# A change to a kernel

A Trainium2 kernel in raw Bass. Each change is traced through the code before it is run; then its result is given, and at the end why.

## The inputs

From the reference program:

~~~python
kernel_name = 'mk_macaron_d1_jaxref_r8_874bb7'
~~~

The reference program's inputs, by name, type and shape:

~~~text
L0_attn_x: float32 [4, 512, 128]
L0_attn_attn_W: float32 [128, 256]
L0_attn_attn_b: float32 [256]
L0_attn_freq_W: float32 [256, 64]
L0_attn_freq_b: float32 [64]
L0_attn_out_W: float32 [128, 128]
L0_attn_out_b: float32 [128]
L0_attn_proj_W: float32 [128, 128]
L0_attn_proj_b: float32 [128]
L0_attn_identity: float32 [128]
L0_ffn_norm_weight: float32 [128]
L0_ffn_router_w: float32 [8, 128]
L0_ffn_router_b: float32 [8]
L0_ffn_fc1_w: float32 [8, 512, 128]
L0_ffn_fc1_b: float32 [8, 512]
L0_ffn_fc2_w: float32 [8, 128, 512]
L0_ffn_fc2_b: float32 [8, 128]
~~~

## The kernel

This version passes the check below. Parts that the changes do not touch are left out, as marked.

~~~python
from contextlib import ExitStack
import numpy as np
import concourse.bass as bass
from concourse import mybir
BATCHES, SEQ, C = 4, 512, 128
P = 128
TOKENS = BATCHES * SEQ
TILES = TOKENS // P
TPB = SEQ // P
EXPERTS, FF = 8, 512
CAP = TOKENS // EXPERTS
FT = FF // P
CT = CAP // P
NF = 64
STEPS = (SEQ - 1).bit_length()
PAD = SEQ // 2
ROW = C + EXPERTS
BLOB = FF + FT * C + FT
LN_EPS, RMS_EPS, MM_EPS, GATE_EPS = 1e-5, 1e-5, 1e-6, 1e-9
PER_TURN = float(1.0 / (2.0 * np.pi))
ROUND = 1.5 * 2.0**23
TWO_PI = 6.283185
DIGITS = 8
SHIFTS = [26, 22, 18, 14, 10, 6, 2, 0]
SEGS = P // EXPERTS
ALU = mybir.AluOpType
ACT = mybir.ActivationFunctionType
F32 = mybir.dt.float32
BF16 = mybir.dt.bfloat16
I32 = mybir.dt.int32
U32 = mybir.dt.uint32
X = mybir.AxisListType.X
CF = {}
for _name, _width in (("ident", P), ("below", P), ("same", P), ("tile_of", TILES), ("slot", CAP), ("part", CT),
                      ("half", CT), ("parity", 2), ("third", 3), ("quarter", P), ("base", 2)):
    CF[_name] = (sum(w for _, w in CF.values()), _width)
CF_WIDTH = sum(w for _, w in CF.values())
def constant_tables():
    f = np.zeros((P, CF_WIDTH), np.float32)
    at = {k: slice(o, o + w) for k, (o, w) in CF.items()}
    p = np.arange(P)
    e, g = p // SEGS, p % SEGS
    f[:, at["ident"]] = np.eye(P)
    f[:, at["below"]] = (e[:, None] == e[None]) & (g[:, None] < g[None])
    f[:, at["same"]] = e[:, None] == e[None]
    f[:, at["tile_of"]] = g[:, None] == np.arange(TILES)[None]
    f[:, at["slot"]] = np.arange(CAP)[None]
    f[:, at["part"]] = p[:, None] + P * np.arange(CT)[None]
    f[:, at["half"]] = f[:, at["part"]] + 0.5
    f[:, at["parity"]] = (e % 2)[:, None] == np.arange(2)[None]
    f[:, at["third"]] = p[:, None] == np.arange(3)[None]
    f[:, at["quarter"]] = (np.arange(P) >= NF)[None] * 0.25
    f[:, at["base"]] = (g * P)[:, None] * f[:, at["parity"]]
    i = np.zeros((P, 2 * DIGITS), np.int32)
    for d, s in enumerate(SHIFTS):
        i[:, d] = g << s
        i[:, DIGITS + d] = s
    i[:, DIGITS - 1] = np.where(g < 4, g, 0x40000000)
    return f, i
class Chain:
    def __init__(self, eng, sem):
        self.eng, self.sem, self.n, self.base = eng, sem, 0, 0
    def mark(self, ins):
        ins.then_inc(self.sem, 1)
        self.n += 1
    def wait(self):
        self.eng.wait_ge(self.sem, self.base + self.n)
    def link(self, ins):
        self.mark(ins)
        self.wait()
def build(nc, x, attn_w, attn_b, freq_w, freq_b, out_w, out_b, proj_w, proj_b, identity,
          norm_w, router_wt, router_b, blob, fc2_b, const_f, const_i, out):
    ctx = ExitStack()
    with ctx:
        def sb(name, shape, dt=F32):
            return ctx.enter_context(nc.sbuf_tensor(name, shape, dt))
        def sem(name):
            return ctx.enter_context(nc.semaphore(name))
        rows_dram = [nc.dram_tensor(f"rows{k}", [TOKENS, ROW], F32, kind="Internal").ap() for k in range(2)]
        acc_dram = [nc.dram_tensor(f"acc{k}", [TOKENS, C], F32, kind="Internal").ap() for k in range(2)]
        cf = sb("cf", [P, CF_WIDTH])
        ci = sb("ci", [P, 2 * DIGITS], I32)
        def at_const(name):
            return CF[name][0], CF[name][0] + CF[name][1]
        def const(name):
            return cf[:, slice(*at_const(name))]
        ident = const("ident")
        xres = sb("xres", [P, TILES, C])
        normed = sb("normed", [P, TILES, ROW])
        stats = sb("stats", [P, TILES, 6])
        mv = sb("mv", [P, TILES, 2])
        newton = sb("newton", [P, 3, TILES])
        newton_b = sb("newton_b", [P, TILES])
        shift_by = sb("shift_by", [P, TILES])
        norm_col = sb("norm_col", [P, 1])
        router_sb = sb("router_sb", [P, EXPERTS])
        router_bias = sb("router_bias", [P, EXPERTS])
        normed_t = sb("normed_t", [P, 2, SEQ])
        logits = sb("logits", [P, TILES, EXPERTS])
        expd = sb("expd", [P, TILES, EXPERTS])
        tok_max = sb("tok_max", [P, TILES])
        tok_sum = sb("tok_sum", [P, TILES])
        tok_rec = sb("tok_rec", [P, TILES])
        prob_et = sb("prob_et", [P, EXPERTS, TILES])
        prob_wide = sb("prob_wide", [P, TILES, EXPERTS, SEGS])
        prefix = sb("prefix", [P, 1], I32)
        cand = sb("cand", [P, 1], I32)
        digit = sb("digit", [P, 1], I32)
        passing = sb("passing", [P, 1])
        enough = sb("enough", [P, 1], BF16)
        compared = sb("compared", [P, TOKENS], BF16)
        prob_t = sb("prob_t", [P, P])
        above = sb("above", [P, P])
        equal = sb("equal", [P, P])
        equal_rank = sb("equal_rank", [P, P])
        picked_eq = sb("picked_eq", [P, P])
        picked = sb("picked", [P, P])
        rank = sb("rank", [P, P])
        ranks_bf = sb("ranks_bf", [P, 2, P], BF16)
        tile_cnt = sb("tile_cnt", [P, 3])
        allowed = sb("allowed", [P, 1])
        picked_end = sb("picked_end", [P, 1])
        own = sb("own", [P, CAP])
        owner = sb("owner", [P, CAP], BF16)
        gates_t = sb("gates_t", [P, P])
        same_bf = sb("same_bf", [P, P], BF16)
        before = sb("before", [P, EXPERTS * CT, P], BF16)
# ... lines 128 to 141 left out
        zeros = sb("zeros", [P, TPB * C])
# ... lines 143 to 164 left out
        quad = ctx.enter_context(nc.psum_tensor("quad", [P, 4, SEQ], F32))
        bank = [ctx.enter_context(nc.psum_tensor(f"bank{i}", [P, SEQ], F32)) for i in range(4)]
        s_const = sem("s_const")
        s_x = [sem(f"s_x{b}") for b in range(BATCHES)]
        s_wts = sem("s_wts")
        s_zeros = sem("s_zeros")
        s_fc2_bias = sem("s_fc2_bias")
        s_expert = [sem(f"s_expert{e}") for e in range(EXPERTS)]
        s_pool = sem("s_pool")
        s_setup = sem("s_setup")
        s_attn_setup = sem("s_attn_setup")
        s_out = sem("s_out")
        s_dve = sem("s_dve")
        ffn = []
        for k in range(2):
            f = {}
            for n in ("normed", "normed_act", "shift", "norm_ps", "norm_t", "logit", "centred", "exp", "prob",
                      "prob_et", "prob_ps", "prob_t", "wide", "cand_ps", "enough", "digit_ps", "cnt", "cnt_ps",
                      "pcnt", "pcnt_ps", "owner", "rank_ps", "token_act", "token", "gates", "gsum_ps", "rows",
                      "take_ps", "take_t", "hid_ps", "hid", "y_ps", "y", "acc", "res",
                      *(f"taken{e}" for e in range(EXPERTS)),
                      *(f"back{b}" for b in range(BATCHES))):
                f[n] = sem(f"s{k}_{n}")
            ffn.append(f)
        a_shift = sem("a_shift")
        a_normed = sem("a_normed")
        a_normed_act = sem("a_normed_act")
        a_norm_ps = sem("a_norm_ps")
        a_norm_t = sem("a_norm_t")
        a_qv_ps = sem("a_qv_ps")
        a_qv = sem("a_qv")
        a_f = sem("a_f")
        a_turns = sem("a_turns")
        a_frac = sem("a_frac")
        a_waves = sem("a_waves")
        a_z = sem("a_z")
        a_qtok = sem("a_qtok")
        a_qt = sem("a_qt")
        a_q = sem("a_q")
        a_gated = sem("a_gated")
        a_proj = sem("a_proj")
        a_res = sem("a_res")
        block = ctx.enter_context(nc.Block())
        x_tiles = x.rearrange("b (t p) c -> p (b t) c", p=P)
        out_tiles = out.rearrange("b (t p) c -> p (b t) c", p=P)
        blob_e = blob.rearrange("(e p) n -> e p n", p=P)
        @block.sync
        def _(sp):
            for b in range(BATCHES):
                tiles = slice(b * TPB, (b + 1) * TPB)
                sp.dma_start(xres[:, tiles, :], x_tiles[:, tiles, :]).then_inc(s_x[b], 16)
            sp.dma_start(cf[:, :], const_f).then_inc(s_const, 16)
            sp.dma_start(ci[:, :], const_i).then_inc(s_const, 16)
            sp.dma_start(norm_col[:, :], norm_w.rearrange("(p a) -> p a", a=1)).then_inc(s_const, 16)
            sp.dma_start(router_sb[:, :], router_wt).then_inc(s_const, 16)
            sp.dma_start(router_bias[:, :], router_b.rearrange("(a e) -> a e", a=1).to_broadcast([P, EXPERTS]))\
              .then_inc(s_const, 16)
            sp.dma_start(attn_w_sb[:, :], attn_w).then_inc(s_wts, 16)
            sp.dma_start(attn_b_sb[:, :], attn_b).then_inc(s_wts, 16)
            sp.dma_start(freq_in[:, :, :], freq_w.rearrange("(h p) n -> p h n", p=P)).then_inc(s_wts, 16)
            sp.dma_start(out_w_sb[:, :], out_w).then_inc(s_wts, 16)
            sp.dma_start(proj_w_sb[:, :], proj_w).then_inc(s_wts, 16)
            sp.dma_start(ident_col[:, :], identity.rearrange("(p a) -> p a", a=1)).then_inc(s_wts, 16)
            for half in range(2):
                sp.dma_start(rows3[:, 0, half * NF:(half + 1) * NF],
                             freq_b.rearrange("(a n) -> a n", a=1).to_broadcast([3, NF])).then_inc(s_wts, 16)
            for n, b in enumerate((out_b, proj_b)):
                sp.dma_start(rows3[:, 1 + n, :], b.rearrange("(a n) -> a n", a=1).to_broadcast([3, C]))\
                  .then_inc(s_wts, 16)
            for k in range(2):
                f = ffn[k]
                sp.wait_ge(f["prob"], 1)
                sp.dma_start(rows_dram[k].rearrange("(t p) n -> p t n", p=P), normed[:, :, :]).then_inc(f["rows"], 16)
                if k == 0:
                    sp.dma_start(fc2_bias[:, :, :].rearrange("p e c -> p (e c)"),
                                 fc2_b.rearrange("(a e) c -> a (e c)", a=1).to_broadcast([P, EXPERTS * C]))\
                      .then_inc(s_fc2_bias, 16)
                    for e in range(EXPERTS):
                        sp.dma_start(weights[:, e, :], blob_e[e, :, :]).then_inc(s_expert[e], 16)
                sp.wait_ge(f["acc"], 16 * BATCHES + 32 * EXPERTS)
                for b in range(BATCHES):
                    tiles = slice(b * TPB, (b + 1) * TPB)
                    sp.dma_start(acc_sb[:, tiles, :], acc_dram[k].rearrange("(t p) c -> p t c", p=P)[:, tiles, :])\
                      .then_inc(f[f"back{b}"], 16)
            for b in range(BATCHES):
                tiles = slice(b * TPB, (b + 1) * TPB)
                sp.wait_ge(ffn[1]["res"], b + 1)
                sp.dma_start(out_tiles[:, tiles, :], xres[:, tiles, :]).then_inc(s_out, 16)
            sp.wait_ge(s_out, 16 * BATCHES)
        def attention_setup(chain):
            g = nc.gpsimd
            chain.eng.wait_ge(s_const, 16 * 5)
            chain.eng.wait_ge(s_wts, 16 * 10)
            g.tensor_copy(q[:, :, 0:PAD], ident_col[:, :].rearrange("p (a b) -> p a b", a=1)
                          .to_broadcast([P, BATCHES, PAD])).then_inc(s_attn_setup, 1)
            for d in range(2):
                g.tensor_scalar(freq_sb[:, :, d, :], freq_in[:, :, :], PER_TURN, None, ALU.mult)\
# ... lines 262 to 277 left out
        def _(pool):
            chain = Chain(pool, s_pool)
            nc.gpsimd.memset(zeros[:, :], 0.0).then_inc(s_zeros, 1)
            nc.gpsimd.memset(ones3[:, :], 1.0).then_inc(s_setup, 1)
            pool.wait_ge(s_zeros, 1)
            for k in range(2):
                for b in range(BATCHES):
                    pool.dma_start(acc_dram[k].rearrange("(p t) c -> p (t c)", p=P)[:, b * TPB * C:(b + 1) * TPB * C],
                                   zeros[:, :]).then_inc(ffn[k]["acc"], 16)
            attention_setup(chain)
            def gather(f, k, e):
                pool.wait_ge(f["token"], e // 2 + 1)
                for c in range(CT):
                    n = e * CT + c
                    nc.gpsimd.indirect_dma_start(
                        out=taken[:, e, c, :], out_offset=None, in_=rows_dram[k],
                        in_offset=bass.IndirectOffsetOnAxis(ap=token_i[:, n:n + 1], axis=0))\
                      .then_inc(f[f"taken{e}"], 16)
            def scatter(f, k, e):
                pool.wait_ge(f["acc"], 16 * BATCHES + 32 * e)
                pool.wait_ge(f["y"], e + 1)
                for c in range(CT):
                    n = e * CT + c
                    nc.gpsimd.indirect_dma_start(
                        out=acc_dram[k], out_offset=bass.IndirectOffsetOnAxis(ap=token_i[:, n:n + 1], axis=0),
                        in_=y_gated[:, e % 4, c, :], in_offset=None, compute_op=ALU.add).then_inc(f["acc"], 16)
            for k in range(2):
                f = ffn[k]
                pool.wait_ge(f["rows"], 16)
                ahead = EXPERTS
                for e in range(ahead):
                    gather(f, k, e)
                for e in range(EXPERTS):
                    scatter(f, k, e)
                    if e + ahead < EXPERTS:
                        gather(f, k, e + ahead)
        @block.scalar
        def _(act):
            def normalise_odd(b, ready):
                for g in range(b * TPB + 1, (b + 1) * TPB, 2):
                    ins = nc.scalar.activation(normed[:, g, 0:C], xres[:, g, :], ACT.Identity,
                                               bias=shift_by[:, g:g + 1], scale=newton[:, 1, g:g + 1])
                ins.then_inc(ready, 1)
            def ffn_act(k):
                f = ffn[k]
                nc.scalar.preload_act_table(ACT.Exp)
                act.wait_ge(f["shift"], 1)
                normalise_odd(0, f["normed_act"])
                normalise_odd(1, f["normed_act"])
                if k == 0:
                    act.wait_ge(s_const, 16 * 5)
                for b in range(BATCHES):
                    act.wait_ge(f["norm_ps"], b + 1)
                    if b >= 2:
                        act.wait_ge(f["logit"], b - 1)
                    nc.scalar.activation(normed_t[:, b % 2, :], bank[b % 2][:, :], ACT.Copy, scale=norm_col[:, 0:1])\
                      .then_inc(f["norm_t"], 1)
                    if b < 2:
                        normalise_odd(b + 2, f["normed_act"])
                act.wait_ge(f["centred"], 1)
                nc.scalar.activation(expd[:, :, :], logits[:, :, :], ACT.Exp).then_inc(f["exp"], 1)
                act.wait_ge(f["prob"], 1)
                for b in range(BATCHES):
                    tiles = slice(b * TPB, (b + 1) * TPB)
                    nc.scalar.activation(
                        prob_wide[:, tiles, :, :],
                        normed[:, tiles, C:ROW].rearrange("p t (e a) -> p t e a", a=1)
                        .to_broadcast([P, TPB, EXPERTS, SEGS]), ACT.Copy).then_inc(f["wide"], 1)
                act.wait_ge(f["prob_ps"], 1)
                nc.scalar.activation(prob_t[:, :], bank[0][:, 0:P], ACT.Copy).then_inc(f["prob_t"], 1)
                act.wait_ge(f["rank_ps"], 4)
                for m in range(2 * CT):
                    n = TILES - 2 * CT + m
                    nc.scalar.activation(before[:, n, 0:P - 1], quad[:, 3, m * P:(m + 1) * P - 1], ACT.Sign,
                                         bias=const("half")[:, m % CT:m % CT + 1], scale=-1.0,
                                         accum_out=token_in[:, n:n + 1])
                nc.scalar.activation(token_f[:, TILES - 2 * CT:TILES],
                                     quad[:, 3, :].rearrange("p (m t) -> p m t", t=P)[:, :, P - 1], ACT.Copy)\
                    .then_inc(f["token_act"], 1)
                for e in range(EXPERTS):
                    for half in range(2):
                        act.wait_ge(f["hid_ps"], 2 * e + half + 1)
                        for t in range(2):
                            ft = 2 * half + t
# ... lines 362 to 366 left out
            nc.scalar.preload_act_table(ACT.Sin)
            act.wait_ge(a_shift, 1)
            normalise_odd(0, a_normed_act)
            normalise_odd(1, a_normed_act)
            for b in range(BATCHES):
                act.wait_ge(a_norm_ps, b + 1)
                if b >= 2:
                    act.wait_ge(a_qv_ps, b - 1)
                nc.scalar.activation(normed_t[:, b % 2, :], bank[b % 2][:, :], ACT.Copy).then_inc(a_norm_t, 1)
                if b < 2:
                    normalise_odd(b + 2, a_normed_act)
                act.wait_ge(a_qv_ps, b + 1)
                nc.scalar.activation(q[:, b, PAD:PAD + SEQ], bank[2][:, :], ACT.Identity,
                                     bias=attn_b_sb[:, 0:1])
                nc.scalar.activation(v[:, b, :], bank[3][:, :], ACT.Identity,
                                     bias=attn_b_sb[:, 1:2]).then_inc(a_qv, 1)
            def copy_q(b, u):
                act.wait_ge(a_qt, u + 1)
                nc.scalar.activation(q[:, b, PAD:PAD + SEQ], bank[b % 2][:, :], ACT.Copy).then_inc(a_q, 1)
            def sines(b, u):
                act.wait_ge(a_frac, u + 1)
                nc.scalar.activation(waves[:, b % 2, :], frac[:, b % 2, :], ACT.Sin, scale=-TWO_PI)\
                  .then_inc(a_waves, 1)
            def whole_turns(b, u):
                act.wait_ge(a_f, u + 1)
                nc.scalar.activation(turns[:, b % 2, :], quad[:, b % 2, :], ACT.Copy, bias=ROUND).then_inc(a_turns, 1)
            for u in range(BATCHES):
                if u >= 3:
# ... lines 395 to 411 left out
        def _(dve):
            chain = Chain(dve, s_dve)
            link = chain.link
            def token_stats(b):
                for g in range(b * TPB, (b + 1) * TPB):
                    chain.mark(nc.vector.bn_stats(stats[:, g, :], xres[:, g, :]))
                chain.wait()
                for g in range(b * TPB, (b + 1) * TPB):
                    chain.mark(nc.vector.bn_aggr(mv[:, g, :], stats[:, g, :]))
            def inverse_root(mul, add, ready):
                val, y, y2 = newton[:, 0, :], newton[:, 1, :], newton[:, 2, :]
                link(nc.vector.tensor_scalar(val, mv[:, :, 1], mul, add, ALU.mult, ALU.add))
                link(nc.vector.tensor_scalar(y.bitcast(I32), val.bitcast(I32), -0.5, 1597463007.0,
                                             ALU.mult, ALU.add))
                for _ in range(3):
                    link(nc.vector.tensor_tensor(y2, y, y, ALU.mult))
                    link(nc.vector.scalar_tensor_tensor(newton_b[:, :], y2, -0.5, val, ALU.mult, ALU.mult))
                    link(nc.vector.scalar_tensor_tensor(y, newton_b[:, :], 1.5, y, ALU.add, ALU.mult))
                nc.vector.scalar_tensor_tensor(shift_by[:, :], mv[:, :, 0], -1.0, y, ALU.mult, ALU.mult)\
                    .then_inc(ready, 1)
            def normalise_even(ready):
                for b in range(BATCHES):
                    for g in range(b * TPB, (b + 1) * TPB, 2):
                        ins = nc.vector.tensor_scalar(normed[:, g, 0:C], xres[:, g, :], mv[:, g, 0:1],
                                                      newton[:, 1, g:g + 1], ALU.subtract, ALU.mult)
                    ins.then_inc(ready, 1)
            def over_tiles(a):
                return a.rearrange("p (t a) -> p t a", a=1).to_broadcast([P, TILES, EXPERTS])
            def ffn_dve(k):
                f = ffn[k]
                chain.wait()
                inverse_root(1.0 + RMS_EPS, LN_EPS * RMS_EPS, f["shift"])
                normalise_even(f["normed"])
                dve.wait_ge(f["logit"], BATCHES)
                link(nc.vector.tensor_tensor(
                    logits[:, :, :], bank[2][:, 0:P].rearrange("p (t e) -> p t e", e=EXPERTS),
                    router_bias[:, :].rearrange("p (a e) -> p a e", a=1).to_broadcast([P, TILES, EXPERTS]), ALU.add))
                link(nc.vector.tensor_reduce(tok_max[:, :], logits[:, :, :], X, ALU.max))
                nc.vector.tensor_tensor(logits[:, :, :], logits[:, :, :], over_tiles(tok_max[:, :]),
                                        ALU.subtract).then_inc(f["centred"], 1)
                dve.wait_ge(f["exp"], 1)
                link(nc.vector.tensor_reduce(tok_sum[:, :], expd[:, :, :], X, ALU.add))
                link(nc.vector.reciprocal(tok_rec[:, :], tok_sum[:, :]))
                nc.vector.tensor_tensor(normed[:, :, C:ROW], expd[:, :, :], over_tiles(tok_rec[:, :]),
                                        ALU.mult).then_inc(f["prob"], 1)
                nc.vector.tensor_tensor(
                    prob_et[:, :, :], expd[:, :, :].rearrange("p t e -> p e t"),
                    tok_rec[:, :].rearrange("p (a t) -> p a t", a=1).to_broadcast([P, EXPERTS, TILES]),
                    ALU.mult).then_inc(f["prob_et"], 1)
                link(nc.vector.memset(prefix[:, :], 0))
                dve.wait_ge(f["cand_ps"], 1)
                link(nc.vector.tensor_tensor(cand[:, :], prefix[:, :], ci[:, 0:1], ALU.bitwise_or))
                for d in range(DIGITS):
                    link(nc.vector.tensor_scalar(compared[:, :], quad[:, :, :].rearrange("p a b -> p (a b)"),
                                                 cand[:, :].bitcast(F32), None, ALU.is_ge, ALU.add,
                                                 accum_out=passing[:, :]))
                    nc.vector.tensor_scalar(enough[:, :], passing[:, :], float(CAP), None, ALU.is_ge)\
                        .then_inc(f["enough"], 1)
                    last = d == DIGITS - 1
                    if not last:
                        link(nc.vector.tensor_tensor(cand[:, :], prefix[:, :], ci[:, d + 1:d + 2], ALU.bitwise_or))
                    dve.wait_ge(f["digit_ps"], d + 1)
                    link(nc.vector.tensor_scalar(digit[:, :], bank[1][:, 0:1], -1.0, None, ALU.add))
                    shift = ci[:, DIGITS + d:DIGITS + d + 1]
                    if not last:
                        chain.mark(nc.vector.scalar_tensor_tensor(cand[:, :], digit[:, :], shift, cand[:, :],
                                                                  ALU.logical_shift_left, ALU.bitwise_or))
                    link(nc.vector.scalar_tensor_tensor(prefix[:, :], digit[:, :], shift, prefix[:, :],
                                                        ALU.logical_shift_left, ALU.bitwise_or))
                thr = prefix[:, :].bitcast(F32)
                dve.wait_ge(f["prob_t"], 1)
                chain.mark(nc.vector.tensor_scalar(above[:, :], prob_t[:, :], thr, None, ALU.is_gt, ALU.add,
                                                   accum_out=tile_cnt[:, 0:1]))
                nc.vector.tensor_scalar(equal[:, :], prob_t[:, :], thr, None, ALU.is_equal, ALU.add,
                                        accum_out=tile_cnt[:, 1:2]).then_inc(f["cnt"], 1)
                dve.wait_ge(f["cnt"], 1)
                link(nc.vector.tensor_tensor_scan(equal_rank[:, :], equal[:, :], equal[:, :], 0.0,
                                                  ALU.add, ALU.bypass))
                dve.wait_ge(f["cnt_ps"], 1)
                link(nc.vector.tensor_scalar(allowed[:, :], bank[1][:, 8:9], -1.0, float(CAP), ALU.mult, ALU.add))
                link(nc.vector.tensor_tensor(allowed[:, :], allowed[:, :], bank[1][:, 9:10], ALU.subtract))
                link(nc.vector.scalar_tensor_tensor(picked_eq[:, :], equal_rank[:, :], allowed[:, :], equal[:, :],
                                                    ALU.is_le, ALU.mult))
                nc.vector.scalar_tensor_tensor(picked[:, :], picked_eq[:, :], 1.0, above[:, :], ALU.mult, ALU.add,
                                               accum_out=tile_cnt[:, 2:3]).then_inc(f["pcnt"], 1)
                dve.wait_ge(f["pcnt"], 1)
                nc.vector.tensor_tensor(gates_t[:, :], prob_t[:, :], picked[:, :], ALU.mult).then_inc(f["gates"], 1)
                link(nc.vector.tensor_tensor_scan(rank[:, :], picked[:, :], picked[:, :], 0.0, ALU.add, ALU.bypass))
                dve.wait_ge(f["pcnt_ps"], 1)
                first_slot = bank[1][:, 16:17]
                for par in range(2):
# ... lines 503 to 506 left out
                nc.vector.scalar_tensor_tensor(owner[:, :], const("slot"), first_slot, own[:, :],
                                               ALU.is_ge, ALU.mult).then_inc(f["owner"], 1)
                for n in range(4):
                    cols = slice(4 * n, 4 * n + 4)
                    if n < 3:
                        dve.wait_ge(f["rank_ps"], n + 1)
                        ranks = quad[:, n, :].rearrange("p (m t) -> p m t", t=P)
                        chain.mark(nc.vector.tensor_copy(token_f[:, cols], ranks[:, :, P - 1]))
                        for m in range(2 * CT):
                            chain.mark(nc.vector.tensor_scalar(
                                before[:, 4 * n + m, 0:P - 1], ranks[:, m, 0:P - 1],
                                const("part")[:, m % CT:m % CT + 1], None,
                                ALU.is_le, ALU.add, accum_out=token_in[:, 4 * n + m:4 * n + m + 1]))
                        chain.wait()
                    else:
                        dve.wait_ge(f["token_act"], 1)
                        link(nc.vector.tensor_scalar(token_in[:, cols], token_in[:, cols], 0.5, (P - 1) / 2,
                                                     ALU.mult, ALU.add))
                    nc.vector.tensor_tensor(token_i[:, cols], token_f[:, cols], token_in[:, cols],
                                            ALU.add).then_inc(f["token"], 1)
                dve.wait_ge(f["gsum_ps"], 1)
                link(nc.vector.tensor_scalar(gate_cap[:, :], bank[3][:, 0:TILES], GATE_EPS, None, ALU.max))
                link(nc.vector.reciprocal(gate_rec[:, :], gate_cap[:, :]))
                link(nc.vector.tensor_scalar(gate_sum[:, :], gate_rec[:, :], 0.5, None, ALU.mult))
                def evacuate(e):
                    dve.wait_ge(f["take_ps"], e + 1)
                    nc.vector.tensor_scalar(taken_t[:, e % 2, :], bank[e % 2][:, 0:CAP], norm_col[:, 0:1], None,
                                            ALU.mult).then_inc(f["take_t"], 1)
                def output(e):
                    dve.wait_ge(f["y_ps"], e + 1)
                    if e >= 4:
                        dve.wait_ge(f["acc"], 16 * BATCHES + 32 * (e - 3))
                    link(nc.vector.tensor_tensor(
                        y_sum[:, e % 2, :, :], bank[2 + e % 2][:, 0:CAP].rearrange("p (a c) -> p a c", a=CT),
                        fc2_bias[:, e, :].rearrange("p (a c) -> p a c", a=1).to_broadcast([P, CT, C]), ALU.add))
                    for c in range(CT):
                        ins = nc.vector.tensor_scalar(y_gated[:, e % 4, c, :], y_sum[:, e % 2, c, :],
                                                      taken[:, e, c, C + e:C + e + 1], None, ALU.mult)
                    ins.then_inc(f["y"], 1)
                if k == 0:
                    dve.wait_ge(s_fc2_bias, 16)
                evacuate(0)
                for e in range(1, EXPERTS):
# ... lines 550 to 554 left out
            def residual(k, b):
                f = ffn[k]
                dve.wait_ge(f[f"back{b}"], 16)
                for g in range(b * TPB, (b + 1) * TPB):
                    ins = nc.vector.scalar_tensor_tensor(xres[:, g, :], acc_sb[:, g, :], gate_sum[:, g:g + 1],
                                                         xres[:, g, :], ALU.mult, ALU.add)
                    if g < (b + 1) * TPB - 1:
                        chain.mark(ins)
                ins.then_inc(f["res"], 1)
                dve.wait_ge(f["res"], b + 1)
            for b in range(BATCHES):
                dve.wait_ge(s_x[b], 16)
                token_stats(b)
            dve.wait_ge(s_const, 16 * 5)
            nc.vector.tensor_copy(ranks_bf[:, :, P - 1], const("base"))
            nc.vector.tensor_copy(same_bf[:, :], const("same")).then_inc(s_setup, 1)
            ffn_dve(0)
            for b in range(BATCHES):
                residual(0, b)
                token_stats(b)
            chain.wait()
            inverse_root(1.0, LN_EPS, a_shift)
            normalise_even(a_normed)
            def fractions(b, u, first=False):
                dve.wait_ge(a_turns, u + 1)
                if not first:
                    dve.wait_ge(a_waves, u - 1)
                nc.vector.scalar_tensor_tensor(frac[:, b % 2, :], turns[:, b % 2, :], -ROUND, quad[:, b % 2, :],
                                               ALU.add, ALU.subtract).then_inc(a_frac, 1)
            def unit_norm(b, u, first=False):
                z = quad[:, 2 + b % 2, :].rearrange("p (t c) -> p t c", c=C)
                dve.wait_ge(a_z, u + 1)
                link(nc.vector.tensor_reduce(z_max[:, b % 2, :], z, X, ALU.max, apply_absolute_value=True))
                link(nc.vector.tensor_scalar(z_max[:, b % 2, :], z_max[:, b % 2, :], MM_EPS, None, ALU.add))
                link(nc.vector.reciprocal(z_rec[:, b % 2, :], z_max[:, b % 2, :]))
                if not first:
                    dve.wait_ge(a_qt, u - 1)
                nc.vector.tensor_tensor(
                    q_tok[:, b % 2, :, :], z,
                    z_rec[:, b % 2, :].rearrange("p (t a) -> p t a", a=1).to_broadcast([P, TPB, C]),
                    ALU.mult).then_inc(a_qtok, 1)
            for u in range(BATCHES):
                fractions(u, u, first=u < 2)
# ... lines 598 to 610 left out
            def add_projected(b):
                dve.wait_ge(a_proj, b + 1)
                link(nc.vector.tensor_tensor(
                    xres[:, b * TPB:(b + 1) * TPB, :], bank[2 + b % 2][:, :].rearrange("p (t c) -> p t c", c=C),
                    xres[:, b * TPB:(b + 1) * TPB, :], ALU.add))
                token_stats(b)
            for b in range(BATCHES):
                dve.wait_ge(a_q, units - BATCHES + b + 1)
                if b >= 2:
                    dve.wait_ge(a_proj, b - 1)
                nc.vector.tensor_tensor(gated[:, b % 2, :], q[:, b, PAD:PAD + SEQ], v[:, b, :],
                                        ALU.mult).then_inc(a_gated, 1)
                if b >= 1:
                    add_projected(b - 1)
# ... lines 625 to 629 left out
        def _(pe):
            def transposes(b, ready, ps_free=None):
                for t in range(TPB):
                    ins = nc.tensor.transpose(bank[b % 2][:, t * P:(t + 1) * P], normed[:, b * TPB + t, 0:C], ident)
                ins.then_inc(ready, 1)
            def ffn_pe(k):
                f = ffn[k]
                def logit_tiles(b):
                    pe.wait_ge(f["norm_t"], b + 1)
                    for t in range(TPB):
                        g = b * TPB + t
                        ins = nc.tensor.matmul(bank[2][:, g * EXPERTS:(g + 1) * EXPERTS],
                                               normed_t[:, b % 2, t * P:(t + 1) * P], router_sb[:, :],
                                               start=True, stop=True)
                    ins.then_inc(f["logit"], 1)
                for b in range(BATCHES):
                    pe.wait_ge(f["normed"], b + 1)
                    pe.wait_ge(f["normed_act"], b + 1)
                    transposes(b, f["norm_ps"])
                    if b >= 1:
                        logit_tiles(b - 1)
                logit_tiles(BATCHES - 1)
                pe.wait_ge(f["prob_et"], 1)
                nc.tensor.transpose(bank[0][:, 0:P], prob_et[:, :, :].rearrange("p e t -> p (e t)"), ident)\
                    .then_inc(f["prob_ps"], 1)
                for b in range(BATCHES):
                    pe.wait_ge(f["wide"], b + 1)
                    for t in range(TPB):
                        ins = nc.tensor.transpose(quad[:, b, t * P:(t + 1) * P],
                                                  prob_wide[:, b * TPB + t, :, :].rearrange("p e j -> p (e j)"), ident)
                ins.then_inc(f["cand_ps"], 1)
                for d in range(DIGITS):
                    pe.wait_ge(f["enough"], d + 1)
                    nc.tensor.matmul(bank[1][:, 0:1], same_bf[:, :], enough[:, :], start=True, stop=True)\
                        .then_inc(f["digit_ps"], 1)
                pe.wait_ge(f["cnt"], 1)
                nc.tensor.matmul(bank[1][:, 8:9], const("same"), tile_cnt[:, 0:1], start=True, stop=True)
                nc.tensor.matmul(bank[1][:, 9:10], const("below"), tile_cnt[:, 1:2], start=True, stop=True)\
                    .then_inc(f["cnt_ps"], 1)
                pe.wait_ge(f["pcnt"], 1)
                nc.tensor.matmul(bank[1][:, 16:17], const("below"), tile_cnt[:, 2:3], start=True, stop=True)\
                    .then_inc(f["pcnt_ps"], 1)
                pe.wait_ge(f["gates"], 1)
                nc.tensor.matmul(bank[3][:, 0:TILES], gates_t[:, :], const("tile_of"), start=True, stop=True)\
                    .then_inc(f["gsum_ps"], 1)
                pe.wait_ge(f["owner"], 1)
                for e in range(EXPERTS):
                    quarter = slice(32 * (e // 2), 32 * (e // 2) + 32)
# ... lines 678 to 684 left out
                def take(e):
                    pe.wait_ge(f[f"taken{e}"], 32)
                    for c in range(CT):
                        ins = nc.tensor.transpose(bank[e % 2][:, c * P:(c + 1) * P], taken[:, e, c, 0:C], ident)
                    ins.then_inc(f["take_ps"], 1)
                def fc1(e):
                    pe.wait_ge(f["take_t"], e + 1)
                    if k == 0:
                        pe.wait_ge(s_expert[e], 16)
                    for ft in range(FT):
                        ins = nc.tensor.matmul(quad[:, 2 * (e % 2) + ft // 2, (ft % 2) * CAP:(ft % 2 + 1) * CAP],
                                               weights[:, e, ft * P:(ft + 1) * P], taken_t[:, e % 2, :],
                                               start=True, stop=True)
                        if ft % 2:
                            ins.then_inc(f["hid_ps"], 1)
                def fc2(e):
                    if e >= 2:
                        pe.wait_ge(f["y"], e - 1)
                    for c in range(CT):
                        for ft in range(FT):
                            if c == 0 and ft % 2 == 0:
                                pe.wait_ge(f["hid"], 2 * e + ft // 2 + 1)
                            ins = nc.tensor.matmul(bank[2 + e % 2][:, c * P:(c + 1) * P],
                                                   hidden[:, e % 2, ft, c * P:(c + 1) * P],
                                                   weights[:, e, FF + ft * C:FF + (ft + 1) * C],
                                                   start=ft == 0, stop=ft == FT - 1)
                    ins.then_inc(f["y_ps"], 1)
# ... lines 712 to 734 left out
            def phases(b, u, shift, first=False):
# ... lines 736 to 745 left out
                nc.tensor.matmul(f_ps, freq_sb[:, 0, :, :].rearrange("p d n -> p (d n)"),
                                 q[:, b, bass.ds(PAD - shift, SEQ)], start=False, stop=False)
                nc.tensor.matmul(f_ps, bias3[:, 0, :], ones3[:, :], start=False, stop=True).then_inc(a_f, 1)
            def row_bias(dst, which):
                nc.tensor.matmul(dst, ones3[:, 0:P], bias3[:, which:which + 1, :].to_broadcast([3, TPB, C]),
                                 start=True, stop=False)
            def scanned(b, u, first=False):
                pe.wait_ge(a_waves, u + 1)
                if not first:
                    pe.wait_ge(a_qtok, u - 1)
                z_ps = quad[:, 2 + b % 2, :]
                for t in range(TPB):
                    nc.tensor.matmul(z_ps[:, t * P:(t + 1) * P], waves[:, b % 2, t * P:(t + 1) * P], out_w_sb[:, :],
                                     start=t == 0, stop=False, skip_group_check=True)
                nc.tensor.matmul(z_ps, ones3[:, 0:P], bias3[:, 1:2, :].to_broadcast([3, TPB, C]),
                                 start=False, stop=True, skip_group_check=True).then_inc(a_z, 1)
            def back(b, u, first=False):
                pe.wait_ge(a_qtok, u + 1)
                if not first:
                    pe.wait_ge(a_q, u - 1)
                for t in range(TPB):
                    ins = nc.tensor.transpose(bank[b % 2][:, t * P:(t + 1) * P], q_tok[:, b % 2, t, :], ident)
                ins.then_inc(a_qt, 1)
# ... lines 769 to 786 left out
            for b in range(BATCHES):
# ... lines 788 to 792 left out
                nc.tensor.matmul(p_ps, ones3[:, 0:P], bias3[:, 2:3, :].to_broadcast([3, TPB, C]),
                                 start=False, stop=True, skip_group_check=True).then_inc(a_proj, 1)
            ffn_pe(1)
_INS = ["x", "attn_w", "attn_b", "freq_w", "freq_b", "out_w", "out_b", "proj_w", "proj_b", "identity",
        "norm_w", "router_wt", "router_b", "blob", "fc2_b", "const_f", "const_i"]
def kernel(L0_attn_x, L0_attn_attn_W, L0_attn_attn_b, L0_attn_freq_W, L0_attn_freq_b, L0_attn_out_W, L0_attn_out_b,
# ... lines 799 to 806 left out
        fc1_b.reshape(EXPERTS, FT, P).transpose(0, 2, 1)], axis=2).reshape(EXPERTS * P, BLOB)
# ... lines 808 to 813 left out
    for name, a in zip(_INS, data):
        a = np.ascontiguousarray(a)
        arrays[f"in_{name}"] = a
        args.append(nc.dram_tensor(f"in_{name}", a.shape, mybir.dt.from_np(a.dtype), kind="ExternalInput").ap())
    out = nc.dram_tensor("out", (BATCHES, SEQ, C), F32, kind="ExternalOutput").ap()
# ... lines 819 to 822 left out
~~~

## The check

Each version is built for the chip and then run in the instruction-level simulator with its race detector on. The run must end, and the outputs must be finite and agree with the reference within bounds. A version can fail by a data race, a semaphore race, a deadlock, NaN or inf, wrong values, a read of memory that it has not written, or a refusal by the build. The simulator fills memory that was never written with NaN and refuses most reads of bytes that still belong to an earlier tile. The race detector takes semaphore waits and drains, with what follows from them, as order. Queue order serves between TensorE's matmuls and transposes, except in the row-tile case below; on another engine it does not order a compute instruction's write after an earlier compute instruction's read, whatever the distance. It also counts as data races, when nothing orders them, two engines on one PSUM bank and 32-partition quadrant, reads included; two matmuls from different row tiles of one tiling mode into one bank and quadrant; and two Pool instructions in which different Q7 cores both read or both write the same 16 partitions, the cores being counted from each operand's start partition. A wait on an engine's compute instruction covers its earlier compute instructions. Most reads of SBUF or PSUM bytes last written under another tensor's name are refused, padding included.

## Change 1, to the kernel above

~~~diff
--- before.py
+++ after.py
@@ -20,8 +20,11 @@
 PER_TURN = float(1.0 / (2.0 * np.pi))
 ROUND = 1.5 * 2.0**23
 TWO_PI = 6.283185
-DIGITS = 8
-SHIFTS = [26, 22, 18, 14, 10, 6, 2, 0]
+SHIFTS = [26, 22, 18, 14, 10, 6, 2]
+DIGITS = len(SHIFTS)
+LOW = 3
+SIGN_TILES = 7
+SIGN_SCALE = 2.0**60
 SEGS = P // EXPERTS
 ALU = mybir.AluOpType
 ACT = mybir.ActivationFunctionType
@@ -51,11 +54,11 @@
     f[:, at["third"]] = p[:, None] == np.arange(3)[None]
     f[:, at["quarter"]] = (np.arange(P) >= NF)[None] * 0.25
     f[:, at["base"]] = (g * P)[:, None] * f[:, at["parity"]]
-    i = np.zeros((P, 2 * DIGITS), np.int32)
+    i = np.zeros((P, 2 * DIGITS + 1 + LOW), np.int32)
     for d, s in enumerate(SHIFTS):
         i[:, d] = g << s
         i[:, DIGITS + d] = s
-    i[:, DIGITS - 1] = np.where(g < 4, g, 0x40000000)
+    i[:, 2 * DIGITS + 1:] = np.arange(1, LOW + 1)[None]
     return f, i
 class Chain:
     def __init__(self, eng, sem):
@@ -79,7 +82,7 @@
         rows_dram = [nc.dram_tensor(f"rows{k}", [TOKENS, ROW], F32, kind="Internal").ap() for k in range(2)]
         acc_dram = [nc.dram_tensor(f"acc{k}", [TOKENS, C], F32, kind="Internal").ap() for k in range(2)]
         cf = sb("cf", [P, CF_WIDTH])
-        ci = sb("ci", [P, 2 * DIGITS], I32)
+        ci = sb("ci", [P, 2 * DIGITS + 1 + LOW], I32)
         def at_const(name):
             return CF[name][0], CF[name][0] + CF[name][1]
         def const(name):
@@ -106,9 +109,18 @@
         prefix = sb("prefix", [P, 1], I32)
         cand = sb("cand", [P, 1], I32)
         digit = sb("digit", [P, 1], I32)
+        cand_neg = sb("cand_neg", [P, 1])
         passing = sb("passing", [P, 1])
+        prob_odd = sb("prob_odd", [P, SIGN_TILES, EXPERTS], I32)
+        signs = sb("signs", [P, SIGN_TILES * P], BF16)
+        sign_sum = sb("sign_sum", [P, 1])
+        needed = sb("needed", [P, 1])
+        cand_low = sb("cand_low", [P, LOW], I32)
+        low_cnt = sb("low_cnt", [P, LOW])
+        low_ok = sb("low_ok", [P, LOW])
+        low_sum = sb("low_sum", [P, 1])
         enough = sb("enough", [P, 1], BF16)
-        compared = sb("compared", [P, TOKENS], BF16)
+        compared = sb("compared", [P, TOKENS - SIGN_TILES * P], BF16)
         prob_t = sb("prob_t", [P, P])
         above = sb("above", [P, P])
         equal = sb("equal", [P, P])
@@ -175,11 +187,12 @@
         s_attn_setup = sem("s_attn_setup")
         s_out = sem("s_out")
         s_dve = sem("s_dve")
+        s_act = sem("s_act")
         ffn = []
         for k in range(2):
             f = {}
             for n in ("normed", "normed_act", "shift", "norm_ps", "norm_t", "logit", "centred", "exp", "prob",
-                      "prob_et", "prob_ps", "prob_t", "wide", "cand_ps", "enough", "digit_ps", "cnt", "cnt_ps",
+                      "prob_et", "prob_ps", "prob_t", "wide", "odd", "cand_ps", "cand_neg", "needed", "low", "low_ps", "enough", "digit_ps", "cnt", "cnt_ps",
                       "pcnt", "pcnt_ps", "owner", "rank_ps", "token_act", "token", "gates", "gsum_ps", "rows",
                       "take_ps", "take_t", "hid_ps", "hid", "y_ps", "y", "acc", "res",
                       *(f"taken{e}" for e in range(EXPERTS)),
@@ -204,6 +217,8 @@
         a_gated = sem("a_gated")
         a_proj = sem("a_proj")
         a_res = sem("a_res")
+        own_tiles = TILES - SIGN_TILES
+        WIDE_PARTS = [(0, 4), (4, own_tiles), (own_tiles, 12), (12, TILES)]
         block = ctx.enter_context(nc.Block())
         x_tiles = x.rearrange("b (t p) c -> p (b t) c", p=P)
         out_tiles = out.rearrange("b (t p) c -> p (b t) c", p=P)
@@ -313,6 +328,7 @@
                         gather(f, k, e + ahead)
         @block.scalar
         def _(act):
+            chain = Chain(act, s_act)
             def normalise_odd(b, ready):
                 for g in range(b * TPB + 1, (b + 1) * TPB, 2):
                     ins = nc.scalar.activation(normed[:, g, 0:C], xres[:, g, :], ACT.Identity,
@@ -337,14 +353,26 @@
                 act.wait_ge(f["centred"], 1)
                 nc.scalar.activation(expd[:, :, :], logits[:, :, :], ACT.Exp).then_inc(f["exp"], 1)
                 act.wait_ge(f["prob"], 1)
-                for b in range(BATCHES):
-                    tiles = slice(b * TPB, (b + 1) * TPB)
+                for t0, t1 in WIDE_PARTS:
+                    if t0 < own_tiles:
+                        src = normed[:, t0:t1, C:ROW]
+                    else:
+                        act.wait_ge(f["odd"], 1)
+                        src = prob_odd[:, t0 - own_tiles:t1 - own_tiles, :].bitcast(F32)
                     nc.scalar.activation(
-                        prob_wide[:, tiles, :, :],
-                        normed[:, tiles, C:ROW].rearrange("p t (e a) -> p t e a", a=1)
-                        .to_broadcast([P, TPB, EXPERTS, SEGS]), ACT.Copy).then_inc(f["wide"], 1)
+                        prob_wide[:, t0:t1, :, :],
+                        src.rearrange("p t (e a) -> p t e a", a=1)
+                        .to_broadcast([P, t1 - t0, EXPERTS, SEGS]), ACT.Copy).then_inc(f["wide"], 1)
                 act.wait_ge(f["prob_ps"], 1)
                 nc.scalar.activation(prob_t[:, :], bank[0][:, 0:P], ACT.Copy).then_inc(f["prob_t"], 1)
+                act.wait_ge(f["cand_ps"], 1)
+                for d in range(DIGITS):
+                    act.wait_ge(f["cand_neg"], d + 1)
+                    chain.link(nc.scalar.activation(
+                        signs[:, :], quad[:, :, :].rearrange("p a b -> p (a b)")[:, own_tiles * P:TOKENS], ACT.Sign,
+                        bias=cand_neg[:, 0:1], scale=SIGN_SCALE, accum_out=sign_sum[:, :]))
+                    nc.scalar.activation(needed[:, :], sign_sum[:, :], ACT.Copy, scale=-0.5,
+                                         bias=float(CAP - SIGN_TILES * P / 2)).then_inc(f["needed"], 1)
                 act.wait_ge(f["rank_ps"], 4)
                 for m in range(2 * CT):
                     n = TILES - 2 * CT + m
@@ -458,28 +486,47 @@
                     prob_et[:, :, :], expd[:, :, :].rearrange("p t e -> p e t"),
                     tok_rec[:, :].rearrange("p (a t) -> p a t", a=1).to_broadcast([P, EXPERTS, TILES]),
                     ALU.mult).then_inc(f["prob_et"], 1)
+                dve.wait_ge(f["prob"], 1)
+                nc.vector.tensor_tensor(
+                    prob_odd[:, :, :], normed[:, own_tiles:TILES, C:ROW].bitcast(I32),
+                    ci[:, 2 * DIGITS + 1:2 * DIGITS + 2].rearrange("p (a b) -> p a b", b=1)
+                    .to_broadcast([P, SIGN_TILES, EXPERTS]), ALU.bitwise_or).then_inc(f["odd"], 1)
                 link(nc.vector.memset(prefix[:, :], 0))
                 dve.wait_ge(f["cand_ps"], 1)
                 link(nc.vector.tensor_tensor(cand[:, :], prefix[:, :], ci[:, 0:1], ALU.bitwise_or))
                 for d in range(DIGITS):
-                    link(nc.vector.tensor_scalar(compared[:, :], quad[:, :, :].rearrange("p a b -> p (a b)"),
-                                                 cand[:, :].bitcast(F32), None, ALU.is_ge, ALU.add,
-                                                 accum_out=passing[:, :]))
-                    nc.vector.tensor_scalar(enough[:, :], passing[:, :], float(CAP), None, ALU.is_ge)\
+                    nc.vector.tensor_scalar(cand_neg[:, :], cand[:, :].bitcast(F32), -SIGN_SCALE, None, ALU.mult)\
+                        .then_inc(f["cand_neg"], 1)
+                    link(nc.vector.tensor_scalar(
+                        compared[:, :], quad[:, :, :].rearrange("p a b -> p (a b)")[:, 0:own_tiles * P],
+                        cand[:, :].bitcast(F32), None, ALU.is_ge, ALU.add, accum_out=passing[:, :]))
+                    dve.wait_ge(f["needed"], d + 1)
+                    nc.vector.tensor_scalar(enough[:, :], passing[:, :], needed[:, :], None, ALU.is_ge)\
                         .then_inc(f["enough"], 1)
                     last = d == DIGITS - 1
                     if not last:
                         link(nc.vector.tensor_tensor(cand[:, :], prefix[:, :], ci[:, d + 1:d + 2], ALU.bitwise_or))
                     dve.wait_ge(f["digit_ps"], d + 1)
-                    link(nc.vector.tensor_scalar(digit[:, :], bank[1][:, 0:1], -1.0, None, ALU.add))
+                    link(nc.vector.tensor_scalar(digit[:, :], bank[1][:, 0:1], -1.0, 0.0, ALU.add, ALU.max))
                     shift = ci[:, DIGITS + d:DIGITS + d + 1]
                     if not last:
                         chain.mark(nc.vector.scalar_tensor_tensor(cand[:, :], digit[:, :], shift, cand[:, :],
                                                                   ALU.logical_shift_left, ALU.bitwise_or))
                     link(nc.vector.scalar_tensor_tensor(prefix[:, :], digit[:, :], shift, prefix[:, :],
                                                         ALU.logical_shift_left, ALU.bitwise_or))
+                link(nc.vector.tensor_tensor(cand_low[:, :], prefix[:, 0:1].to_broadcast([P, LOW]),
+                                             ci[:, 2 * DIGITS + 1:2 * DIGITS + 1 + LOW], ALU.bitwise_or))
+                dve.wait_ge(f["prob_t"], 1)
+                for n in range(LOW):
+                    ins = nc.vector.tensor_scalar(above[:, :], prob_t[:, :], cand_low[:, n:n + 1].bitcast(F32), None,
+                                                  ALU.is_ge, ALU.add, accum_out=low_cnt[:, n:n + 1])
+                    ins.then_inc(f["low"], 1)
+                dve.wait_ge(f["low_ps"], 1)
+                link(nc.vector.tensor_scalar(low_ok[:, :], bank[1][:, 24:24 + LOW], float(CAP), None,
+                                             ALU.is_ge, ALU.add, accum_out=low_sum[:, :]))
+                link(nc.vector.tensor_copy(digit[:, :], low_sum[:, :]))
+                link(nc.vector.tensor_tensor(prefix[:, :], digit[:, :], prefix[:, :], ALU.bitwise_or))
                 thr = prefix[:, :].bitcast(F32)
-                dve.wait_ge(f["prob_t"], 1)
                 chain.mark(nc.vector.tensor_scalar(above[:, :], prob_t[:, :], thr, None, ALU.is_gt, ALU.add,
                                                    accum_out=tile_cnt[:, 0:1]))
                 nc.vector.tensor_scalar(equal[:, :], prob_t[:, :], thr, None, ALU.is_equal, ALU.add,
@@ -652,16 +699,19 @@
                 pe.wait_ge(f["prob_et"], 1)
                 nc.tensor.transpose(bank[0][:, 0:P], prob_et[:, :, :].rearrange("p e t -> p (e t)"), ident)\
                     .then_inc(f["prob_ps"], 1)
-                for b in range(BATCHES):
-                    pe.wait_ge(f["wide"], b + 1)
-                    for t in range(TPB):
-                        ins = nc.tensor.transpose(quad[:, b, t * P:(t + 1) * P],
-                                                  prob_wide[:, b * TPB + t, :, :].rearrange("p e j -> p (e j)"), ident)
+                for n, (t0, t1) in enumerate(WIDE_PARTS):
+                    pe.wait_ge(f["wide"], n + 1)
+                    for t in range(t0, t1):
+                        ins = nc.tensor.transpose(quad[:, t // TPB, (t % TPB) * P:(t % TPB + 1) * P],
+                                                  prob_wide[:, t, :, :].rearrange("p e j -> p (e j)"), ident)
                 ins.then_inc(f["cand_ps"], 1)
                 for d in range(DIGITS):
                     pe.wait_ge(f["enough"], d + 1)
                     nc.tensor.matmul(bank[1][:, 0:1], same_bf[:, :], enough[:, :], start=True, stop=True)\
                         .then_inc(f["digit_ps"], 1)
+                pe.wait_ge(f["low"], LOW)
+                nc.tensor.matmul(bank[1][:, 24:24 + LOW], const("same"), low_cnt[:, :], start=True, stop=True)\
+                    .then_inc(f["low_ps"], 1)
                 pe.wait_ge(f["cnt"], 1)
                 nc.tensor.matmul(bank[1][:, 8:9], const("same"), tile_cnt[:, 0:1], start=True, stop=True)
                 nc.tensor.matmul(bank[1][:, 9:10], const("below"), tile_cnt[:, 1:2], start=True, stop=True)\
~~~

### Trace

1. Hunks in order.
   - Constants: `DIGITS` 8 to 7, last shift 2; new `LOW = 3`, `SIGN_TILES = 7`, `SIGN_SCALE = 2**60`.
   - `i` and `ci` widen to 2·7+1+3 = 18 columns; columns 15 to 17 hold 1, 2, 3.
   - New SBUF: `cand_neg`, `prob_odd` [P,7,8], `signs` [P,896] BF16, `sign_sum`, `needed`, `cand_low`, `low_cnt`, `low_ok`, `low_sum`; `compared` shrinks to [P,1152].
   - New semaphores: `s_act`, and `odd`, `cand_neg`, `needed`, `low`, `low_ps` per `ffn[k]`.
   - `own_tiles` = 9; `WIDE_PARTS` = (0,4), (4,9), (9,12), (12,16).
   - ACT: a `chain`, a split of the `prob_wide` copies, a seven-trip Sign loop over `quad`.
   - DVE: `prob_odd`, a shortened compare, `needed` as threshold, a final two-bit search.
   - PE: transposes grouped by `WIDE_PARTS`, one matmul into `bank[1][:, 24:27]`.

2. Constants. `i[:, d] = g << s` fills columns 0 to 6 and shifts fill 7 to 13. Column 14 stays zero; `ci[:, 15:16]` is 1 and `ci[:, 15:18]` is 1, 2, 3. The top digit reaches 15<<26 plus lower bits, enough for a probability of 1.0 (0x3F800000). Digits cover bits 29 down to 2, and the low search covers bits 1 and 0. Column indices agree.

3. Space and semaphores. `signs` adds 1792 bytes per partition and `compared` gives back 1792; the rest is a few hundred bytes. Semaphores: 8 before `s_expert`, 8 of those, 5 more, 2·47 = 94, and 18 `a_` ones make 133 in the old code. Eleven more give 144, under the 256 that exist per core.

4. `prob_odd`. It reads `normed[:, 9:16, C:ROW]` after `dve.wait_ge(f["prob"], 1)`, so the write of that slice is complete. It ORs in 1 and increments `odd`. ACT reaches parts 2 and 3 only after `act.wait_ge(f["odd"], 1)`. Are all 16 tiles written? The parts have 4+5+3+4 = 16 tiles, and `wide` climbs to 4, matching PE's `n + 1`. For k = 1 the semaphores are a separate set. Every tile of `prob_wide` is therefore written before its transpose.

5. PE transposes. Tile t goes to `quad[:, t // 4, (t % 4)*128 ...]`: tile 0 to bank 0, tile 8 to bank 2 columns 0:128, tile 9 to bank 2 columns 128:256, tile 15 to bank 3. `cand_ps` is incremented on the last transpose. DVE has its `cand_ps` wait, and ACT gains `act.wait_ge(f["cand_ps"], 1)`. No reader of `quad` starts ahead of the transposes.

6. Arithmetic of the split count. With S the sum of signs over 896 elements, the count above is (S+896)/2. `needed` = −0.5·S + 256 − 448. Then `passing >= needed` equals passing + count >= 256. Can a sign be 0? Candidates have bit 0 clear (lowest shift 2) and `prob_odd` has it set, so equality cannot occur; the affine step is one fused multiply-add, as the Trainium skill's ScalarE page states, so the scaled difference keeps its sign. The counting is sound.

7. Loop handshakes, d = 0. DVE writes `cand_neg`, count 1; ACT waits for 1, runs Sign, `chain.link` makes it wait for its own completion, then writes `needed`, count 1. DVE waits `needed >= 1` before `enough`; PE then raises `digit_ps` to 1.
   - d = 3: could `cand_neg` be rewritten while ACT reads the old one? DVE has already waited `needed >= 3`, which follows the earlier Sign.
   - Could ACT overwrite `needed` while DVE's `enough` reads it? ACT first waits `cand_neg >= 4`, issued after DVE waited `digit_ps >= 3`, which follows `enough`.
   - d = 6: counts end at 7 on each side; `last` skips the candidate rewrite.
   No cycle appears here, and the SBUF scalars are ordered.

8. PSUM use inside that loop. DVE reads `quad...[:, 0:own_tiles * P]`, columns 0 to 1151. ACT reads `[:, own_tiles * P:TOKENS]`, columns 1152 to 2047. One bank is 2 KiB, or 512 fp32, and `quad` is [P,4,512], with four further full banks, filling all eight. Do the halves meet in a bank? Bank 2 covers columns 1024 to 1535. DVE touches 1024 to 1151 of it (tile 8), ACT 1152 to 1535 (tiles 9, 10, 11). The columns are disjoint but the bank is the same, on all four partition quadrants.

9. Is there an order between those two reads? DVE issues `cand_neg` with its increment, then the compare with no wait between them. ACT's Sign waits only on `cand_neg >= d+1`, which does not cover the later compare. DVE waits `needed` only after the compare. Neither read follows the other through a semaphore, for any d from 0 to 6. The Trainium skill's PSUM page says a ScalarE read and a VectorE read of one bank and quadrant collide even at disjoint columns, and the check counts such reads as a race. The first trip of the first FFN already has it.

10. The low search. `cand_low` is linked before use, the `prob_t` wait moved ahead of its first read, and three compares raise `low` to 3. PE waits `LOW`, writes `bank[1][:, 24:27]`, and DVE waits `low_ps` before reading. PE wrote `bank[1]` last at `digit_ps` 7, whose DVE read fed `prefix`, linked before the low compares; no overlap there. `low_sum` counts 0 to 3 passing candidates, which is the two-bit value, and it is copied to I32 before the OR. The repeated writes to `above` are unread scratch until it is written once more after `low_ps`.

11. Operands. The new ops use forms the kernel already has: bitwise ops on I32, a [P,1] F32 scalar, Sign with `accum_out`, and SBUF outputs only. Nothing printed points to a build refusal. Some lines of `ffn_act`, `ffn_dve` and `ffn_pe` are left out, but the loop of step 9 is printed whole.

12. Weighing. The only fault found is the split at tile 9, inside bank 2, with both engines released by the same step. It holds on every trip. The DVE compare over 1152 columns and the ACT Sign over 896 should also overlap in time. The forecast is a PSUM bank race reported at the first digit, ahead of any effect on values.

Verdict before the run: it fails with a data race (chance of passing: 4 in 100).

### Result

The version failed with a data race.

~~~text
PsumBankConflict: PSUM bank conflict (core 0): Activation READ(quad) and the earlier DVE READ(quad) both use PSUM bank 2, partitions 0-31, and nothing orders them: the earlier instruction is DVE instruction #66 and engine Activation is only synchronized with DVE instructions through #65.
Prior Instruction I-816 : DVE TensorScalarPtr out=[dt.bfloat16@compared_set:[[1152, 128], [1, 1152]], dt.float32@passing_set:[[1, 128], [1, 1]]] in=[dt.float32@quad_set:[[2048, 128], [1, 1152]], dt.float32@cand_set:[[1, 128], [1, 1]]] op0=AluOpType.is_ge reverse0=False op1=AluOpType.add reverse1=False apply_transpose=False is_tensor_scalar_addr=False is_scalar_tensor_tensor=False is_tensor_tensor_scan=False negate_second_output=False  update:S[s_dve]++1
Current Instruction I-422 : ACT Activation wait:S[s0_cand_neg]>=1 out=[dt.bfloat16@signs_set:[[896, 128], [1, 896]], dt.float32@sign_sum_set:[[1, 128], [1, 1]]] in=[dt.float32@quad_set+1152:[[2048, 128], [1, 896]], dt.float32@cand_neg_set:[[1, 128], [1, 1]], 1152921504606847000, 0] func=ActivationFunctionType.Sign  update:S[s_act]++1
~~~

## Trying a fix

Steps 8 and 9 already found this: with `SIGN_TILES = 7`, the message's DVE read I-816 of columns 0 to 1151 and Activation read I-422 from column 1152 share PSUM bank 2, unordered. Moving the cut to column 1024 separates the banks and keeps both reads concurrent.

~~~diff
--- before.py
+++ after.py
@@ -24,5 +24,5 @@
 DIGITS = len(SHIFTS)
 LOW = 3
-SIGN_TILES = 7
+SIGN_TILES = 8
 SIGN_SCALE = 2.0**60
 SEGS = P // EXPERTS
~~~

DVE then reads only `quad` banks 0 and 1, and ACT only 2 and 3. `own_tiles` becomes 8, the parts still cover 16 tiles, and `needed` subtracts 512 instead of 448. `signs` grows by the bytes that `compared` loses; `prob_odd` gains 32 bytes per partition. The main remaining risk is a fault the first one hid, such as the three unwaited writes to the scratch `above`; it seems smaller than the chance of a clean run. Chance of passing: 82 in 100.

The patched version failed with a data race.

~~~text
RaceCondition: Single-core race (core 0)
WRITE(above) without proper synchronization with prior op WRITE(above) which is DVE instruction #113, but this WRITE is only synchronized with DVE instructions through #112.
Prior Instruction I-906 : DVE TensorScalarPtr wait:S[s0_prob_t]>=1 out=[dt.float32@above_set:[[128, 128], [1, 128]], dt.float32@low_cnt_set:[[3, 128], [1, 1]]] in=[dt.float32@prob_t_set:[[128, 128], [1, 128]], dt.float32@cand_low_set:[[3, 128], [1, 1]]] op0=AluOpType.is_ge reverse0=False op1=AluOpType.add reverse1=False apply_transpose=False is_tensor_scalar_addr=False is_scalar_tensor_tensor=False is_tensor_tensor_scan=False negate_second_output=False  update:S[s0_low]++1
[cut]
~~~

### A second try, on top of the first

The `quad` conflict is gone, and a race that it hid now shows. The low search, which change 1 added, writes all of `above` on each of its `LOW` trips and puts no wait between them. The message's prior I-906 is the first trip: it carries the `prob_t` wait and increments `s0_low`. It is DVE instruction #113, and the later write to `above` is synchronized only through #112. The message is cut before that current instruction, but the second trip is the next write in the code. The third trip repeats the slip; the write after the loop is covered by the `low_ps` wait, since PE waited for `LOW`. A repair has to make each trip finish before the next write. A wait on the trip's own increment of `low` does so without new scratch memory, and leaves PE's count of 3 alone.

~~~diff
--- before.py
+++ after.py
@@ -522,4 +522,5 @@
                                                   ALU.is_ge, ALU.add, accum_out=low_cnt[:, n:n + 1])
                     ins.then_inc(f["low"], 1)
+                    dve.wait_ge(f["low"], n + 1)
                 dve.wait_ge(f["low_ps"], 1)
                 link(nc.vector.tensor_scalar(low_ok[:, :], bank[1][:, 24:24 + LOW], float(CAP), None,
~~~

Each trip waits for `low` at 1, 2 and 3, all raised by DVE itself before the wait, so no deadlock can arise. Every later increment follows the wait, so the counts are safe, and PE still sees 3. No byte or semaphore is added. The other scratch outputs, `compared` and `signs`, are already linked on each trip. What remains is an unseen fault in values or later code, which weighs little. Chance of passing: 90 in 100.

The patched version passed the check.

The run confirms that a wait on each trip's own increment of `low` closes the write race and that no further fault shows in the check; the patched version was not run on a chip. The first edit cures the bank conflict. The second orders the writes of the three low compares, whose scratch output nothing reads, so it meets the check's rule and changes no value that is used. The second try said that a repair has to make each trip finish before the next write; a separate scratch tensor for each trip would also have removed the race. The split at tile 8 stays, with ACT and DVE reading `quad` concurrently. No other place needs mending.

## Why change 1 failed

Two rules decide the case. ScalarE and VectorE reads of one PSUM bank and quadrant must be ordered, even at disjoint columns: the check states it, and the Trainium skill's PSUM page reports such pairs as measured. Before the change, one DVE compare covered all of `quad`, and in `ffn_act` ACT read `quad` only after `rank_ps` reached 4.

The second rule, which the first run could not reach, is that the race detector wants a wait or drain between two DVE writes of the same bytes. Queue order does not serve there, even when nothing reads the bytes. Before the change, the per-digit output `compared` was linked on every trip, and `above` was written once in each FFN.

The output on a chip is at risk from the bank conflict: for two such reads that overlap in time the page reports `PSUM_COLLISION`, and says that colliding readers mostly get wrong data. This kernel on a chip: not run.

The trace in hindsight. Steps 8 and 9 decided the first failure. Step 10 missed the second: it took the repeated writes to `above` as harmless because they are unread scratch, but the race detector asks for order between them all the same. The first run stopped at the first digit and so could not show this; the run of the first try did. The forecast of that try named those writes as a risk and left them without a wait.

Step 11 has a slip: "SBUF outputs only" is false, since the added matmul writes PSUM, `bank[1][:, 24:24 + LOW]`. It does not touch either finding.

The recounts of columns, of 133 and 144 printed semaphores, and of the 1792 bytes hold. The patched version passed with the arithmetic of step 6 at eight tiles, where `needed` subtracts 512. Steps 3 and 11 rest on printed lines only.

To carry over. When a change splits one PSUM access by columns between two engines on the same 32-partition quadrant, convert the split column to a bank number (512 fp32 each) and check that it falls on a bank boundary or that a semaphore orders the two accesses; disjoint columns do not suffice. In a new loop on VectorE, check also that a wait or a drain separates repeated writes to the same bytes of a scratch tensor, even an unread one.
